# A change to a kernel

A Trainium2 kernel in Tile for eight cores. Each change is traced through the code before it is run; then its result is given, and at the end why.

## The inputs

From the reference program:

~~~python
kernel_name = 'mk_adaln_d1_jaxref_r8_597daf'
~~~

The reference program's inputs, by name, type and shape, before any split over the cores:

~~~text
L0_attn_x: bfloat16 [4, 512, 128]
L0_attn_emb_weight: bfloat16 [32, 16]
L0_attn_qkv_w: bfloat16 [3072, 128]
L0_attn_o_w: bfloat16 [128, 1024]
L0_ffn_router_w: bfloat16 [160, 128]
L0_ffn_expert_bias: bfloat16 [160]
L0_ffn_w_gate: bfloat16 [160, 64, 128]
L0_ffn_w_down: bfloat16 [160, 128, 64]
L0_ffn_w_gate_shared: bfloat16 [64, 128]
L0_ffn_w_down_shared: bfloat16 [128, 64]
L0_c: bfloat16 [4, 128]
L0_wmod: bfloat16 [128, 768]
~~~

## The kernel

This version passes the check below. Lines that stand in the diff are not repeated here, as marked.

~~~python
import numpy as np
import ml_dtypes
from concourse import mybir
import concourse.bass as bass
BF = mybir.dt.bfloat16
F32 = mybir.dt.float32
I32 = mybir.dt.int32
AF = mybir.ActivationFunctionType
OP = mybir.AluOpType
AX = mybir.AxisListType
OKSUM = 128 * 32 + 16 * 512
LOWS = [0, 1, 2, 3, 4, 5, 6, 7, 8, 12, 16, 23, 32, 46, 64, 91]
def input_shard_spec():
    return {
        "L0_attn_x": (("core_a", "core_b"), None, None),
        "L0_c": (("core_a", "core_b"), None),
    }
def _bucket(rel):
    a = abs(rel)
    b = max(k for k in range(16) if LOWS[k] <= a)
    return b + (16 if rel > 0 else 0)
def _bias_select():
    d = np.zeros((2, 32, 512), np.float32)
    for half, s in ((0, 1), (1, -1)):
        far = 31 if s > 0 else 15
        for n in range(511):
            d[half, _bucket(s * (255 - n)), n] += 1.0
            d[half, far, n] -= 1.0
    return d
def kernel(tc, ins, outs):
    nc = tc.nc
    bf16 = ml_dtypes.bfloat16
    eye = np.eye(128, dtype=np.float32)
    c_sel = nc.inline_tensor(_bias_select().astype(bf16), name="c_sel")
    c_perm = nc.inline_tensor(np.stack([np.concatenate([eye[::-1], eye], 1), np.concatenate([eye, eye[::-1]], 1)]).astype(bf16), name="c_perm")
    c_eye = nc.inline_tensor(eye.astype(bf16), name="c_eye")
    c_eye32 = nc.inline_tensor(eye, name="c_eye32")
    x = ins["L0_attn_x"]
    cv = ins["L0_c"]
    wmod = ins["L0_wmod"]
    qkv = ins["L0_attn_qkv_w"]
    o_w = ins["L0_attn_o_w"]
    emb = ins["L0_attn_emb_weight"]
    rw = ins["L0_ffn_router_w"]
    eb = ins["L0_ffn_expert_bias"]
    wg = ins["L0_ffn_w_gate"].rearrange("e i h -> (e i) h")
    wd = ins["L0_ffn_w_down"]
    wgs = ins["L0_ffn_w_gate_shared"]
# ... lines 49 to 61 stand in the diff
        pa = st_a.enter_context(tc.psum_pool(name="pa", bufs=4))
        wup = cst.tile([128, 512], BF, name="wup")
        nc.vector.memset(wup[:], 0.0)
        pe_half = nc.tensor.snap(nc.tensor.partition_id() % 2)
        xt = cst.tile([128, 4, 128], BF, name="xt")
# ... lines 67 to 73 stand in the diff
        nc.gpsimd.dma_start(out=em[:], in_=emb[:, :])
        p_half = nc.gpsimd.snap(nc.gpsimd.partition_id() % 2)
        perm = cst.tile([128, 256], BF, name="perm")
        nc.gpsimd.dma_start(out=perm[:], in_=c_perm[bass.ds(p_half, 1), :, :].rearrange("o p f -> p (o f)"))
        wm = cst.tile([128, 768], BF, name="wm")
        nc.sync.dma_start(out=wm[:], in_=wmod[:, :])
        wq = cst.tile([128, 3072], BF, name="wq")
        for j in range(3):
            nc.sync.dma_start_transpose(out=wq[:, 1024 * j:1024 * j + 1024].unsqueeze(1), in_=qkv[1024 * j:1024 * j + 1024, :])
        wgT = cst.tile([128, 10240], BF, name="wgT")
        wdD = cst.tile([128, 20480], BF, name="wdD")
        owT = cst.tile([128, 8, 128], BF, name="owT")
        rwT = cst.tile([128, 160], BF, name="rwT")
        wgsT = cst.tile([128, 64], BF, name="wgsT")
        xres = cst.tile([128, 2, 128], BF, name="xres")
        def fuse_wd(eng, k):
            o = 1 if k >= 8 else 0
            blk = wdD[64:128, 2048 * k:2048 * k + 2048].rearrange("p (k r) -> p k r", r=256)
            eng.tensor_copy(blk[:, :, o:o + 128], blk[:, :, o + 127:o + 255])
        def wd_ap(p):
            c = 256 * p + (1 if p >= 64 else 0)
            return wdD[:, c:c + 128]
        def warm(pool, tag, n):
            wps = pool.tile([128, 512], F32, name="wps", tag=tag)
            for _ in range(n):
# ... lines 99 to 109 stand in the diff
        nc.vector.memset(V[:, :, :, 64:65], 1.0)
        cex = cst.tile([128, 1], F32, name="cex")
        crec = cst.tile([128, 1], F32, name="crec")
# ... lines 113 to 122 stand in the diff
        rs1 = cst.tile([128, 4], F32, name="rs1")
        xn = cst.tile([128, 4, 128], BF, name="xn")
        hT = cst.tile([128, 512], BF, name="hT")
        hTq = cst.tile([128, 256], BF, name="hTq")
        warm(pa, "pa", 3)
        e_ps = pa.tile([16, 512], F32, name="e_ps", tag="pa")
        nc.tensor.matmul(e_ps[:], lhsT=em[:], rhs=sel[:, bass.ds(pe_half, 1), :].rearrange("p o f -> p (o f)"), start=True, stop=True)
        warm(pa, "pa", 3)
        e_sb = cst.tile([16, 512], BF, name="e_sb")
        nc.scalar.activation(cex[:], cT[:], AF.Exp, scale=-1.0)
        nc.scalar.activation(e_sb[:], e_ps[:], AF.Exp)
        nc.gpsimd.dma_start(out=e_dram[:, :], in_=e_sb[:])
        nc.vector.bn_stats(st1[:, 0, :], xt[:, 0, :])
        nc.vector.tensor_scalar(cex[:], cex[:], 1.0, None, OP.add)
        nc.vector.bn_stats(st1[:, 1, :], xt[:, 1, :])
        nc.vector.reciprocal(crec[:], cex[:])
        nc.vector.bn_stats(st1[:, 2, :], xt[:, 2, :])
# ... lines 140 to 150 stand in the diff
                nc.tensor.matmul(modc_ps[:, n:n + 1], lhsT=wm[:, 128 * j:128 * j + 128], rhs=schl[:, z:z + 1], start=(z == 0), stop=(z == 1))
        warm(pa, "pa", 1)
        nmr = cst.tile([128, 1], F32, name="nmr")
        nc.vector.tensor_scalar(nmr[:], mv1[:, 3, 0:1], rs1[:, 3:4], -1.0, OP.mult, OP.mult)
        for a in range(3):
            nc.vector.tensor_scalar(xn[:, a, :], xt[:, a, :], mv1[:, a, 0:1], rs1[:, a:a + 1], OP.subtract, OP.mult)
        nc.scalar.activation(xn[:, 3, :], xt[:, 3, :], AF.Identity, scale=rs1[:, 3:4], bias=nmr[:])
        nc.vector.tensor_add(modc[:], modc_ps[:], madd[:])
        hq_ps = pa.tile([128, 256], F32, name="hq_ps", tag="pa")
        h_ps = [pa.tile([128, 256], F32, name=f"h_ps{z}", tag="pa") for z in range(2)]
        for a in range(4):
            xa = xn[:, bass.ds(pe_half * (3 - 2 * a) + a, 1), :].rearrange("p o d -> p (o d)")
            if a < 2:
                nc.tensor.matmul(hq_ps[:, 128 * a:128 * a + 128], lhsT=xa, rhs=perm[:, 128:256], start=True, stop=True)
            nc.tensor.matmul(h_ps[a // 2][:, 128 * (a % 2):128 * (a % 2) + 128], lhsT=xa, rhs=perm[:, 0:128], start=True, stop=True)
        warm(big, "big", 2)
# ... lines 167 to 177 stand in the diff
        nc.sync.dma_start(out=idn32[:], in_=c_eye32[:, :])
        ebias = cst.tile([1, 160], BF, name="ebias")
# ... lines 180 to 280 stand in the diff
        selx = cst.tile([32, 32, 64], BF, name="selx")
# ... lines 282 to 559 stand in the diff
                            nc.vector.tensor_add(sf[:, 128 * a:128 * a + 128], sf[:, 128 * a:128 * a + 128], B[:, o:o + 128])
                        mxr = wrk.tile([128, 1], F32, name="mxr")
# ... lines 562 to 568 stand in the diff
                        for a in range(4):
                            nc.tensor.transpose(tp_ps[:, 128 * a:128 * a + 128], pf[:, 128 * a:128 * a + 128], idn[:])
                        nc.vector.tensor_copy(pf[:, 512:1024], tp_ps[:])
# ... lines 572 to 587 stand in the diff
~~~

## The check

Each version is built for the chip and then run in the instruction-level simulator with its race detector on. The run must end, and the outputs must be finite and agree with the reference within bounds. A version can fail by a data race, a semaphore race, a deadlock, NaN or inf, wrong values, a read of memory that it has not written, or a refusal by the build. The simulator fills memory that was never written with NaN and refuses most reads of bytes that still belong to an earlier tile. Tile gives a tile its slot at its first write; tiles of one tag take their slots in the order in which the code first writes them, while other ready work may be reordered; a deadlock over slots is found when the kernel is built. The race detector takes semaphore waits and drains, with what follows from them, as order. Queue order serves between TensorE's matmuls and transposes, except in the row-tile case below; on another engine it does not order a compute instruction's write after an earlier compute instruction's read, whatever the distance. It also counts as data races, when nothing orders them, two engines on one PSUM bank and 32-partition quadrant, reads included; two matmuls from different row tiles of one tiling mode into one bank and quadrant; and two Pool instructions in which different Q7 cores both read or both write the same 16 partitions, the cores being counted from each operand's start partition. A wait on an engine's compute instruction covers its earlier compute instructions. Most reads of SBUF or PSUM bytes last written under another tensor's name are refused, padding included.

## Change 1, to the kernel above

~~~diff
--- before.py
+++ after.py
@@ -49,13 +49,15 @@
     wds = ins["L0_ffn_w_down_shared"]
     b_dram = nc.dram_tensor("b_scr", [16, 512], F32)
     e_dram = nc.dram_tensor("e_scr", [16, 512], BF)
-    c_dram = nc.dram_tensor("c_scr", [128, 256], BF)
+    c_dram = [nc.dram_tensor(f"c_scr{t}", [128, 128], BF) for t in range(2)]
     from contextlib import ExitStack
     ET = mybir.EngineType
     with ExitStack() as st:
         cst = st.enter_context(tc.sbuf_pool(name="cst", bufs=1))
-        wrk = st.enter_context(tc.sbuf_pool(name="wrk", bufs=2))
-        rng = st.enter_context(tc.sbuf_pool(name="rng", bufs=14))
+        wrk = st.enter_context(tc.sbuf_pool(name="wrk", bufs=3))
+        prg = st.enter_context(tc.sbuf_pool(name="prg", bufs=5))
+        srg = st.enter_context(tc.sbuf_pool(name="srg", bufs=20))
+        crg = st.enter_context(tc.sbuf_pool(name="crg", bufs=3))
         big = st.enter_context(tc.psum_pool(name="big", bufs=2))
         st.enter_context(tc.manual_schedule(engines={ET.PE, ET.Activation, ET.DVE, ET.Pool, ET.SP}))
         st_a = ExitStack()
@@ -67,7 +69,7 @@
         nc.sync.dma_start(out=xt[:], in_=x[0].rearrange("(a p) d -> p a d", p=128))
         cT = cst.tile([128, 1], BF, name="cT")
         nc.scalar.dma_start(out=cT[:], in_=cv.rearrange("o d -> d o"))
-        nc.scalar.preload_act_table_set("natural_log_exp_and_others")
+        nc.scalar.preload_act_table_set("exp_and_others")
         sel = cst.tile([32, 2, 512], BF, name="sel")
         nc.gpsimd.dma_start(out=sel[:], in_=c_sel.rearrange("o p f -> p o f"))
         em = cst.tile([32, 16], BF, name="em")
@@ -99,11 +101,11 @@
                 nc.tensor.matmul(wps[:], lhsT=wup[:, 0:128], rhs=wup[:], start=True, stop=True)
         one_k = cst.tile([1, 128], BF, name="one_k")
         one_c = cst.tile([128, 1], F32, name="one_c")
-        eps = cst.tile([128, 1], F32, name="eps")
         madd = cst.tile([128, 4], F32, name="madd")
         V = cst.tile([128, 4, 16, 65], BF, name="V")
-        nc.vector.memset(eps[:], 1e-5)
         nc.vector.memset(one_k[:], 1.0)
+        nhalf = cst.tile([128, 4], F32, name="nhalf")
+        nc.vector.memset(nhalf[:], -0.5)
         nc.vector.memset(one_c[:], 1.0)
         nc.vector.memset(madd[:], 0.0)
         nc.vector.memset(madd[:, 1::2], 1.0)
@@ -113,10 +115,8 @@
         sc32 = cst.tile([128, 1], F32, name="sc32")
         schl = cst.tile([128, 2], BF, name="schl")
         schl_b = cst.tile([128, 2, 128], BF, name="schl_b")
-        modg = cst.tile([128, 2, 128], F32, name="modg")
         gsgn = cst.tile([128, 2, 128], F32, name="gsgn")
         gate = cst.tile([128, 2, 128], F32, name="gate")
-        gmag = cst.tile([128, 2, 128], F32, name="gmag")
         modc = cst.tile([128, 4], F32, name="modc")
         st1 = cst.tile([128, 4, 6], F32, name="st1")
         mv1 = cst.tile([128, 4, 2], F32, name="mv1")
@@ -140,11 +140,11 @@
         nc.vector.tensor_mul(sc32[:], cT[:], crec[:])
         nc.vector.bn_stats(st1[:, 3, :], xt[:, 3, :])
         nc.vector.tensor_copy(schl[:, 0:1], sc32[:])
+        nc.vector.tensor_sub(schl[:, 1:2], sc32[:], schl[:, 0:1])
         for a in range(4):
             nc.vector.bn_aggr(mv1[:, a, :], st1[:, a, :])
-        nc.vector.tensor_sub(schl[:, 1:2], sc32[:], schl[:, 0:1])
-        nc.scalar.activation(rs1[:], mv1[:, :, 1], AF.Ln, bias=eps[:])
-        nc.scalar.activation(rs1[:], rs1[:], AF.Exp, scale=-0.5)
+        nc.gpsimd.tensor_scalar(rs1[:], mv1[:, :, 1], 1e-5, None, OP.add)
+        nc.gpsimd.tensor_tensor(rs1[:], rs1[:], nhalf[:], OP.pow)
         modc_ps = pa.tile([128, 4], F32, name="modc_ps", tag="pa")
         for n, j in enumerate((0, 1, 3, 4)):
             for z in range(2):
@@ -167,11 +167,6 @@
         nc.scalar.activation(hTq[:], hq_ps[:], AF.Identity, scale=modc[:, 1:2], bias=modc[:, 0:1])
         for z in range(2):
             nc.vector.tensor_scalar(hT[:, 256 * z:256 * z + 256], h_ps[z][:], modc[:, 1:2], modc[:, 0:1], OP.mult, OP.add)
-        E = cst.tile([128, 16, 384], BF, name="E")
-        base = e_dram[:, :]
-        for g in range(4):
-            src = bass.AP(base.tensor, 4 * g * 512, [[1, 128], [512, 4], [1, 384]])
-            nc.sync.dma_start(out=E[:, 4 * g:4 * g + 4, :], in_=src)
         idn = cst.tile([128, 128], BF, name="idn")
         nc.sync.dma_start(out=idn[:], in_=c_eye[:, :])
         idn32 = cst.tile([128, 128], F32, name="idn32")
@@ -180,101 +175,97 @@
         nc.sync.dma_start(out=ebias[:], in_=eb[:].unsqueeze(0))
         wds_n = cst.tile([128, 64], BF, name="wds_n")
         nc.sync.dma_start(out=wds_n[:], in_=wds[:, :])
-        s_half = nc.sync.snap(nc.sync.partition_id() % 2)
-        nc.sync.dma_start(out=xres[:], in_=x[0, bass.ds(s_half * 256, 256), :].rearrange("(p t) d -> p t d", t=2))
         nc.sync.dma_start_transpose(out=owT[:], in_=o_w[:, :])
         nc.sync.dma_start_transpose(out=rwT[:].unsqueeze(1), in_=rw[:, :])
         nc.sync.dma_start_transpose(out=wgsT[:].unsqueeze(1), in_=wgs[:, :])
+        s_half = nc.sync.snap(nc.sync.partition_id() % 2)
+        E = cst.tile([128, 16, 384], BF, name="E")
+        base = e_dram[:, :]
+        for g in range(4):
+            src = bass.AP(base.tensor, 4 * g * 512, [[1, 128], [512, 4], [1, 384]])
+            nc.sync.dma_start(out=E[:, 4 * g:4 * g + 4, :], in_=src)
         for q in range(4):
             nc.sync.dma_start_transpose(out=wgT[:, 2560 * q:2560 * q + 2560].unsqueeze(1), in_=wg[2560 * q:2560 * q + 2560, :])
+        for t in range(2):
+            nc.sync.dma_start(out=xres[:, t, :], in_=x[0, bass.ds(s_half * (384 - 256 * t) + 128 * t, 128), :])
         wd_flat = wd[:, :, :]
-        WCH = [0, 32, 64, 96, 128, 160]
-        for q in range(5):
-            r0 = 128 * WCH[q] - (q == 4)
-            nr = 128 * (WCH[q + 1] - WCH[q])
+        def load_wd(q):
+            r0 = 4096 * q - (q == 4)
             nc.sync.dma_start_transpose(
-                out=wdD[:, 128 * WCH[q]:128 * WCH[q + 1]].unsqueeze(1),
-                in_=bass.AP(wd_flat.tensor, 64 * r0, [[64, nr], [1, 128]]))
+                out=wdD[:, 4096 * q:4096 * q + 4096].unsqueeze(1),
+                in_=bass.AP(wd_flat.tensor, 64 * r0, [[64, 4096], [1, 128]]))
+        load_wd(0)
+        load_wd(1)
         QT = cst.tile([128, 8, 256], BF, name="QT")
         KT = cst.tile([128, 8, 512], BF, name="KT")
-        aT = cst.tile([128, 8, 256], BF, name="aT")
+        aT = cst.tile([128, 8, 2, 128], BF, name="aT")
         rec = cst.tile([128, 8, 2, 2, 1], F32, name="rec")
-        Pt, Av, As, Tp = {}, {}, {}, {}
+        Pt, Av, As, Tp, Sp = {}, {}, {}, {}, {}
+        ORD = [(1, 0, 2, 3), (2, 1, 0, 3)]
         def evac(eng, out, in_):
             if eng is nc.scalar:
                 nc.scalar.activation(out, in_, AF.Copy)
             else:
                 eng.tensor_copy(out, in_)
-        Qp = {}
         def proj_q(p, eng=nc.vector):
             q_ps = pa.tile([128, 256], F32, name="q_ps", tag="pa")
             nc.tensor.matmul(q_ps[:], lhsT=wq[:, 128 * p:128 * p + 128], rhs=hTq[:], start=True, stop=True)
-            Qp[p] = q_ps
-            if eng is not None:
-                evac(eng, QT[:, p, :], q_ps[:])
+            evac(eng, QT[:, p, :], q_ps[:])
         def proj_k(p):
-            if p == 0:
-                for z in range(2):
-                    k_ps = pa.tile([128, 256], F32, name="k_ps", tag="pa")
-                    nc.tensor.matmul(k_ps[:], lhsT=wq[:, 1024:1152], rhs=hT[:, 256 * z:256 * z + 256], start=True, stop=True)
-                    nc.vector.tensor_copy(KT[:, 0, 256 * z:256 * z + 256], k_ps[:])
-                    if z == 0:
-                        scores(0, 0)
-                return
             k_ps = pa.tile([128, 512], F32, name="k_ps", tag="pa")
             nc.tensor.matmul(k_ps[:], lhsT=wq[:, 1024 + 128 * p:1024 + 128 * p + 128], rhs=hT[:], start=True, stop=True)
             nc.vector.tensor_copy(KT[:, p, :], k_ps[:])
-        def proj_v(a, g, pool, tag, eng):
-            v_ps = pool.tile([128, 8, 64], F32, name="v_ps", tag=tag)
+        def proj_v(a, g, eng):
+            v_ps = pa.tile([128, 8, 64], F32, name="v_ps", tag="pa")
             nc.tensor.matmul(v_ps[:], lhsT=hT[:, 128 * a:128 * a + 128], rhs=wq[:, 2048 + 512 * g:2048 + 512 * g + 512], start=True, stop=True)
-            if eng is nc.scalar:
-                nc.scalar.activation(V[:, a, 8 * g:8 * g + 8, 0:64], v_ps[:], AF.Copy)
-            else:
-                eng.tensor_copy(V[:, a, 8 * g:8 * g + 8, 0:64], v_ps[:])
-        def scores(p, c):
-            if c == 0:
-                Pt[p] = rng.tile([128, 2, 4, 256], BF, name="P", tag="r4")
-            s_ps = big.tile([128, 2, 2, 256], F32, name="s_ps", tag="big")
-            for a in range(2):
-                ka = 2 * c + a
+            evac(eng, V[:, a, 8 * g:8 * g + 8, 0:64], v_ps[:])
+        def scores(i, slots=range(4)):
+            t, p = divmod(i, 8)
+            if i not in Sp:
+                Sp[i] = big.tile([128, 2, 4, 128], F32, name="s_ps", tag="big")
+                Pt[i] = prg.tile([128, 2, 4, 128], BF, name="P", tag="p2")
+            for s_ in slots:
+                ka = ORD[t][s_]
                 for h in range(2):
                     nc.tensor.matmul(
-                        s_ps[:, h, a, :],
+                        Sp[i][:, h, s_, :],
                         lhsT=KT[64 * h:64 * h + 64, p, 128 * ka:128 * ka + 128],
-                        rhs=QT[64 * h:64 * h + 64, p, :], start=True, stop=True)
-            nc.scalar.activation(Pt[p][:, :, 2 * c:2 * c + 2, :], s_ps[:], AF.Exp, scale=0.125)
-        def emul0(p):
-            P = Pt[p]
-            Eb = E[:, 2 * p:2 * p + 2, :]
-            nc.gpsimd.tensor_mul(P[:, :, 1, :], P[:, :, 1, :], Eb[:, :, 0:256])
-            nc.vector.tensor_mul(P[:, :, 0, :], P[:, :, 0, :], Eb[:, :, 128:384])
-        def emul2(p):
-            P = Pt[p]
-            nc.vector.tensor_mul(P[:, :, 2, 128:256], P[:, :, 2, 128:256], E[:, 2 * p:2 * p + 2, 0:128])
-        def av_mm(p):
-            P = Pt[p]
-            av = pa.tile([128, 2, 2, 65], F32, name="av", tag="pa")
-            Av[p] = av
-            for qt in range(2):
-                for h in range(2):
-                    for n, a in enumerate((3, 0, 2, 1)):
-                        nc.tensor.matmul(av[:, qt, h, :], lhsT=P[:, h, a, 128 * qt:128 * qt + 128], rhs=V[:, a, 2 * p + h, :], start=(n == 0), stop=(n == 3))
-        def norm(p):
-            av = Av[p]
-            nc.vector.reciprocal(rec[:, p], av[:, :, :, 64:65])
-            As[p] = wrk.tile([128, 2, 2, 64], BF, name="a_sb")
-            nc.vector.tensor_mul(As[p][:], av[:, :, :, 0:64], rec[:, p].to_broadcast([128, 2, 2, 64]))
-        def transp_mm(p, a_sb, pool=None):
+                        rhs=QT[64 * h:64 * h + 64, p, 128 * t:128 * t + 128], start=True, stop=True)
+        def expo(i, a=0, b=4):
+            nc.scalar.activation(Pt[i][:, :, a:b, :], Sp[i][:, :, a:b, :], AF.Exp, scale=0.125)
+        def emul(i):
+            t, p = divmod(i, 8)
+            P = Pt[i]
+            Eb = E[:, 2 * p:2 * p + 2, :].rearrange("p h (s q) -> p h s q", q=128)
+            if t == 0:
+                nc.gpsimd.tensor_mul(P[:, :, 0:2, :], P[:, :, 0:2, :], Eb[:, :, 0:2, :])
+            else:
+                nc.gpsimd.tensor_mul(P[:, :, 0, :], P[:, :, 0, :], Eb[:, :, 0, :])
+                nc.vector.tensor_mul(P[:, :, 1:3, :], P[:, :, 1:3, :], Eb[:, :, 1:3, :])
+        def av_mm(i):
+            t, p = divmod(i, 8)
+            P = Pt[i]
+            av = pa.tile([128, 2, 65], F32, name="av", tag="pa")
+            Av[i] = av
+            for h in range(2):
+                for n, s_ in enumerate((3, 2, 1, 0)):
+                    nc.tensor.matmul(av[:, h, :], lhsT=P[:, h, s_, :], rhs=V[:, ORD[t][s_], 2 * p + h, :], start=(n == 0), stop=(n == 3))
+        def norm(i):
+            t, p = divmod(i, 8)
+            av = Av[i]
+            nc.vector.reciprocal(rec[:, p, t], av[:, :, 64:65])
+            As[i] = wrk.tile([128, 2, 64], BF, name="a_sb")
+            nc.vector.tensor_mul(As[i][:], av[:, :, 0:64], rec[:, p, t].to_broadcast([128, 2, 64]))
+        def transp_mm(i, a_sb, pool=None):
             if pool is None:
-                t_ps = pa.tile([128, 256], F32, name="t_ps", tag="pa")
+                t_ps = pa.tile([128, 128], F32, name="t_ps", tag="pa")
             else:
-                t_ps = pool.tile([128, 256], F32, name="t_ps", tag="ps")
-            for i in range(2):
-                src = a_sb[:, bass.ds(pe_half * (1 - 2 * i) + i, 1), :, :].rearrange("p o h d -> p (o h d)")
-                nc.tensor.matmul(t_ps[:, 128 * i:128 * i + 128], lhsT=src, rhs=perm[:, 128:256], start=True, stop=True)
-            Tp[p] = t_ps
-        def transp_evac(p, eng):
-            evac(eng, aT[:, p, :], Tp[p][:])
+                t_ps = pool.tile([128, 128], F32, name="t_ps", tag="ps")
+            nc.tensor.matmul(t_ps[:], lhsT=a_sb[:].rearrange("p h d -> p (h d)"), rhs=perm[:, 128:256], start=True, stop=True)
+            Tp[i] = t_ps
+        def transp_evac(i, eng):
+            t, p = divmod(i, 8)
+            evac(eng, aT[:, p, t, :], Tp[i][:])
         rga = cst.tile([128, 128], F32, name="rga")
         xdg = cst.tile([128, 2, 128], F32, name="xdg")
         rw32 = cst.tile([128, 160], F32, name="rw32")
@@ -282,278 +273,287 @@
         wdsT = cst.tile([64, 128], BF, name="wdsT")
         cntE = cst.tile([16, 1], F32, name="cntE")
         ejk = cst.tile([16, 512], BF, name="ejk")
+        lok = cst.tile([128, 32], F32, name="lok")
+        cnt = cst.tile([128, 1], F32, name="cnt")
+        okf = cst.tile([1, 1], I32, name="okf")
+        att, xps, lgp, cbp, acc, Su, Ct = {}, {}, {}, {}, {}, {}, {}
+        def gates():
+            modg_ps = pa.tile([128, 2, 128], F32, name="modg_ps", tag="pa")
+            for n, j in enumerate((2, 5)):
+                for z in range(2):
+                    nc.tensor.matmul(modg_ps[:, n, :], lhsT=schl_b[:, z, :], rhs=wm[:, 128 * j:128 * j + 128], start=(z == 0), stop=(z == 1))
+            nc.vector.tensor_scalar(gsgn[:], modg_ps[:], 0.0, -0.5, OP.is_ge, OP.add)
+            nc.vector.tensor_copy(gate[:], modg_ps[:])
+            nc.vector.scalar_tensor_tensor(gate[:], gate[:], -1.0, gate[:], OP.mult, OP.max)
+            nc.vector.scalar_tensor_tensor(gate[:], gate[:], 0.5, gsgn[:], OP.max, OP.mult)
         def aside(i):
-            if i == 0:
-                nc.gpsimd.tensor_copy(schl_b[:], schl[:].unsqueeze(2).to_broadcast([128, 2, 128]))
-                modg_ps = pa.tile([128, 2, 128], F32, name="modg_ps", tag="pa")
-                for n, j in enumerate((2, 5)):
-                    for z in range(2):
-                        nc.tensor.matmul(modg_ps[:, n, :], lhsT=schl_b[:, z, :], rhs=wm[:, 128 * j:128 * j + 128], start=(z == 0), stop=(z == 1))
-                nc.scalar.activation(modg[:], modg_ps[:], AF.Copy)
             if i == 1:
-                nc.gpsimd.tensor_scalar(gsgn[:], modg[:], 0.0, 2.0, OP.is_ge, OP.mult)
-            if i == 2:
-                nc.gpsimd.tensor_scalar(gsgn[:], gsgn[:], -1.0, None, OP.add)
-            if i == 3:
-                nc.gpsimd.tensor_mul(gmag[:], modg[:], gsgn[:])
-            if i == 4:
-                nc.gpsimd.tensor_scalar(gmag[:], gmag[:], 0.25, None, OP.max)
-            if i == 5:
-                nc.scalar.activation(rga[:], gmag[:, 0, :], AF.Ln)
-                nc.scalar.activation(rga[:], rga[:], AF.Exp, scale=-1.0)
-                nc.gpsimd.tensor_mul(gate[:], gmag[:], gsgn[:])
+                gates()
+            if i == 9:
                 nc.gpsimd.tensor_copy(rw32[:], rwT[:])
-            if i == 6:
-                nc.gpsimd.tensor_mul(rga[:], rga[:], gsgn[:, 0, :])
-                nc.gpsimd.tensor_mul(xdg[:], xres[:], rga[:].unsqueeze(1).to_broadcast([128, 2, 128]))
                 ds_ps = pa.tile([64, 128], BF, name="ds_ps", tag="pa")
                 nc.tensor.transpose(ds_ps[:], wds_n[:], idn[:])
                 nc.vector.tensor_copy(wdsT[:], ds_ps[:])
-                nc.vector.tensor_scalar(ejk[:], e_sb[:], 1e-10, None, OP.is_ge)
-                nc.vector.scalar_tensor_tensor(ejk[:], e_sb[:], 1e10, ejk[:], OP.is_le, OP.mult, accum_out=cntE[:])
-        lok = cst.tile([128, 32], F32, name="lok")
-        cnt = cst.tile([128, 1], F32, name="cnt")
-        okf = cst.tile([1, 1], I32, name="okf")
-        okp = []
-        def range_check(i):
-            recf = rec[:].rearrange("p a b c o -> p (a b c o)")
-            if i == 0:
-                nc.vector.tensor_scalar(lok[:], recf, 1e-30, None, OP.is_ge)
-                nc.vector.scalar_tensor_tensor(lok[:], recf, 1e20, lok[:], OP.is_le, OP.mult, accum_out=cnt[:])
-            else:
-                ok_ps = pa.tile([1, 1], F32, name="ok_ps", tag="pa")
-                nc.tensor.matmul(ok_ps[:], lhsT=cnt[:], rhs=one_c[:], start=True, stop=False)
-                nc.tensor.matmul(ok_ps[:], lhsT=cntE[:], rhs=one_c[0:16, :], start=False, stop=True)
-                nc.vector.tensor_copy(okf[:], ok_ps[:])
-        att = {}
-        def oproj(t, ps):
-            if t not in att:
-                att[t] = big.tile([128, 128], F32, name=f"att{t}", tag="big")
-                nc.tensor.matmul(att[t][:], lhsT=idn32[:], rhs=xdg[:, t, :], start=True, stop=False)
-            for p in ps:
-                nc.tensor.matmul(att[t][:], lhsT=aT[:, p, t::2], rhs=owT[:, p, :], start=False, stop=(p == 7))
-        late_q = set()
-        proj_q(0, nc.scalar)
-        proj_k(0)
-        proj_v(0, 0, pa, "pa", nc.scalar)
-        scores(0, 1)
-        proj_q(1)
-        proj_k(1)
-        proj_v(1, 0, pa, "pa", nc.scalar)
-        for p in range(8):
-            if p == 7:
-                emul0(7)
-            if p >= 1:
-                emul2(p - 1)
-                if 2 <= p + 1 < 8 and p + 1 in late_q:
-                    evac(nc.vector, QT[:, p + 1, :], Qp[p + 1][:])
-                av_mm(p - 1)
-                norm(p - 1)
-            if p < 7:
-                emul0(p)
-                scores(p + 1, 0)
-            if 1 <= p < 7:
-                transp_mm(p - 1, As[p - 1])
-                transp_evac(p - 1, nc.vector if p < 6 else nc.scalar)
-            if p < 6:
-                proj_k(p + 2)
-            if p < 7:
-                scores(p + 1, 1)
-            if p == 0:
-                proj_v(2, 0, pa, "pa", nc.vector)
-                proj_v(3, 0, pa, "pa", nc.scalar)
-            if 1 <= p < 5:
-                proj_v(p - 1, 1, pa, "pa", nc.scalar)
-            if p < 6:
-                late_q.add(p + 2)
-                proj_q(p + 2, None)
-            if p < 7:
-                aside(p)
-        emul2(7)
-        oproj(0, range(6))
-        transp_mm(6, As[6])
-        transp_evac(6, nc.scalar)
-        av_mm(7)
-        norm(7)
-        range_check(0)
-        oproj(0, [6])
-        oproj(1, range(7))
-        transp_mm(7, As[7])
-        range_check(1)
-        transp_evac(7, nc.scalar)
-        oproj(0, [7])
-        oproj(1, [7])
-        for k in range(10):
-            fuse_wd(nc.gpsimd, k)
-        for k in range(2):
-            nc.gpsimd.tensor_copy(selx[:, 16 * k:16 * k + 16, :], idn[0:32, 16 * k:16 * k + 16].unsqueeze(2).to_broadcast([32, 16, 64]))
-        st_a.close()
-        avp = st.enter_context(tc.psum_pool(name="avp", bufs=2))
-        psp = st.enter_context(tc.psum_pool(name="psp", bufs=2))
+            if i == 7:
+                nc.vector.reciprocal(rga[:], gate[:, 0, :])
+                nc.gpsimd.tensor_mul(xdg[:], xres[:], rga[:].unsqueeze(1).to_broadcast([128, 2, 128]))
+            if i in (10, 11):
+                k = i - 10
+                nc.gpsimd.tensor_copy(selx[:, 16 * k:16 * k + 16, :], idn[0:32, 16 * k:16 * k + 16].unsqueeze(2).to_broadcast([32, 16, 64]))
         x1 = cst.tile([128, 2, 128], F32, name="x1")
         st2 = cst.tile([128, 2, 6], F32, name="st2")
         mv2 = cst.tile([128, 2, 2], F32, name="mv2")
         rs2 = cst.tile([128, 2], F32, name="rs2")
         xn2 = cst.tile([128, 2, 128], F32, name="xn2")
-        xc2 = cst.tile([128, 2, 128], F32, name="xc2")
-        hhi = cst.tile([128, 256], BF, name="hhi")
-        hfu = cst.tile([128, 256], F32, name="hfu")
-        pex = cst.tile([128, 2, 160], F32, name="pex")
+        hhi = cst.tile([128, 2, 128], BF, name="hhi")
+        hfu = cst.tile([128, 2, 128], F32, name="hfu")
         prb = cst.tile([128, 2, 160], F32, name="prb")
         prz = cst.tile([128, 2, 160], F32, name="prz")
+        msk = cst.tile([128, 2, 160], F32, name="msk")
         mx8 = cst.tile([128, 2, 8], F32, name="mx8")
         sm = cst.tile([128, 2], F32, name="sm")
         rsm = cst.tile([128, 2], F32, name="rsm")
         cmb = cst.tile([128, 2, 160], BF, name="cmb")
-        cbT = cst.tile([128, 256], BF, name="cbT")
-        cb0 = cst.tile([32, 256], BF, name="cb0")
-        ssh = cst.tile([64, 256], BF, name="ssh")
+        cbT = cst.tile([128, 2, 128], BF, name="cbT")
+        cb0 = cst.tile([32, 2, 128], BF, name="cb0")
+        ssh = cst.tile([64, 2, 128], BF, name="ssh")
         xsh = cst.tile([128, 2, 128], F32, name="xsh")
         yt = cst.tile([128, 2, 128], F32, name="yt")
         NS = 16
-        def tail(first, yout):
-            if first:
-                warm(avp, "av", 8)
+        mode = ["pa"]
+        def ptile(shape, dt, name):
+            if mode[0] == "pa":
+                return pa.tile(shape, dt, name=name, tag="pa")
+            return psp.tile(shape, dt, name=name, tag="ps")
+        def oproj(t, ps):
+            if t not in att:
+                att[t] = ptile([128, 128], F32, f"att{t}")
+                nc.tensor.matmul(att[t][:], lhsT=idn32[:], rhs=xdg[:, t, :], start=True, stop=False)
+            for p in ps:
+                nc.tensor.matmul(att[t][:], lhsT=aT[:, p, t, :], rhs=owT[:, p, :], start=False, stop=(p == 7))
+        def x1_stage(t):
+            nc.vector.tensor_mul(x1[:, t, :], att[t][:], gate[:, 0, :])
+            nc.vector.bn_stats(st2[:, t, :], x1[:, t, :])
+            nc.vector.bn_aggr(mv2[:, t, :], st2[:, t, :])
+            nc.gpsimd.tensor_scalar(rs2[:, t:t + 1], mv2[:, t, 1:2], 1e-5, None, OP.add)
+            nc.gpsimd.tensor_tensor(rs2[:, t:t + 1], rs2[:, t:t + 1], nhalf[:, 0:1], OP.pow)
+            nc.vector.tensor_scalar(xn2[:, t, :], x1[:, t, :], mv2[:, t, 0:1], rs2[:, t:t + 1], OP.subtract, OP.mult)
+        def x2_mm(t):
+            xps[t] = ptile([128, 128], F32, f"x2_ps{t}")
+            nc.tensor.transpose(xps[t][:], xn2[:, t, :], idn32[:])
+        def x2_evac(t):
+            nc.vector.tensor_scalar(hfu[:, t, :], xps[t][:], modc[:, 3:4], modc[:, 2:3], OP.mult, OP.add)
+            nc.vector.tensor_copy(hhi[:, t, :], hfu[:, t, :])
+        def lg_mm(t):
+            lgp[t] = ptile([128, 160], F32, f"lg_ps{t}")
+            nc.tensor.matmul(lgp[t][:], lhsT=one_k[:], rhs=ebias[:], start=True, stop=False)
+            nc.tensor.matmul(lgp[t][:], lhsT=hfu[:, t, :], rhs=rw32[:], start=False, stop=True)
+        def lg_post(t):
+            nc.vector.max(mx8[:, t, :], lgp[t][:])
+            nc.vector.match_replace(prz[:, t, :], mx8[:, t, :], lgp[t][:], -3.0e38)
+            nc.gpsimd.tensor_scalar(msk[:, t, :], prz[:, t, :], -2.9e38, None, OP.is_le)
+            nc.scalar.activation(prb[:, t, :], lgp[t][:], AF.Tanh, scale=0.5)
+        def cmb_stage(t):
+            nc.vector.scalar_tensor_tensor(cmb[:, t, :], prb[:, t, :], 1.0, msk[:, t, :], OP.add, OP.mult, accum_out=sm[:, t:t + 1])
+            cbp[t] = ptile([128, 2, 128], BF, f"cb_ps{t}")
+            nc.tensor.transpose(cbp[t][:, 0, :], cmb[:, t, 2 * NS:160], idn[:])
+            nc.tensor.transpose(cbp[t][0:32, 1, :], cmb[:, t, 0:2 * NS], idn[:])
+        def cb_evac(t):
+            nc.vector.tensor_copy(cbT[:, t, :], cbp[t][:, 0, :])
+            nc.gpsimd.dma_start(out=bass.AP(c_dram[t][:, :].tensor, 0, [[128, 64], [8192, 2], [1, 128]]), in_=cbT[:, t, :])
+            nc.vector.tensor_copy(cb0[:, t, :], cbp[t][0:32, 1, :])
+        def fetch(t, c):
+            C = crg.tile([128, 16, 128], BF, name="C", tag="c4")
+            Ct[t, c] = C
+            for par in range(2):
+                src = bass.AP(c_dram[t][:, :].tensor, par * 8192 + (c - 1) * 2048, [[0, 64], [128, 16], [1, 128]])
+                nc.sync.dma_start(out=C[64 * par:64 * par + 64, :, :], in_=src)
+        def up(t, g):
+            S = srg.tile([128, 8, 128], BF, name="S", tag="s2")
+            Su[t, g] = S
+            u_ps = big.tile([128, 8, 128], F32, name="u_ps", tag="big")
+            for j in range(8):
+                p = 8 * g + j
+                nc.tensor.matmul(u_ps[:, j, :], lhsT=wgT[:, 128 * p:128 * p + 128], rhs=hhi[:, t, :], start=True, stop=True)
+            nc.scalar.activation(S[:], u_ps[:], AF.Silu)
+        def weigh(t, g):
+            S = Su[t, g]
+            if 8 * g < NS:
+                for z in range(2):
+                    cs_ps = psp.tile([128, 4, 128], F32, name="cs_ps", tag="ps")
+                    for j in range(4):
+                        p = 8 * g + 4 * z + j
+                        nc.tensor.matmul(cs_ps[:, j, :], lhsT=selx[:, 2 * p:2 * p + 2, :], rhs=cb0[:, t, :], start=True, stop=True)
+                    nc.vector.tensor_mul(S[:, 4 * z:4 * z + 4, :], S[:, 4 * z:4 * z + 4, :], cs_ps[:])
             else:
-                att.clear()
-                for t in range(2):
-                    oproj(t, range(8))
-            for t in range(2):
-                nc.vector.tensor_mul(x1[:, t, :], att[t][:], gate[:, 0, :])
-            for t in range(2):
-                nc.vector.bn_stats(st2[:, t, :], x1[:, t, :])
-            for t in range(2):
-                nc.vector.bn_aggr(mv2[:, t, :], st2[:, t, :])
-            nc.scalar.activation(rs2[:], mv2[:, :, 1], AF.Ln, bias=eps[:])
-            nc.scalar.activation(rs2[:], rs2[:], AF.Exp, scale=-0.5)
-            for t in range(2):
-                nc.vector.tensor_scalar(xc2[:, t, :], x1[:, t, :], mv2[:, t, 0:1], None, OP.subtract)
-            nc.vector.tensor_scalar(xn2[:, 0, :], xc2[:, 0, :], rs2[:, 0:1], None, OP.mult)
-            nc.scalar.activation(xn2[:, 1, :], xc2[:, 1, :], AF.Copy, scale=rs2[:, 1:2])
-            x2_ps = [psp.tile([128, 128], F32, name=f"x2_ps{t}", tag="ps") for t in range(2)]
-            for t in range(2):
-                nc.tensor.transpose(x2_ps[t][:], xn2[:, t, :], idn32[:])
-            lg_ps = [avp.tile([128, 160], F32, name=f"lg_ps{t}", tag="av") for t in range(2)]
-            for t in range(2):
-                nc.tensor.matmul(lg_ps[t][:], lhsT=one_k[:], rhs=ebias[:], start=True, stop=False)
-            def sl(t):
-                return slice(128 * t, 128 * t + 128)
-            nc.vector.tensor_scalar(hfu[:, sl(0)], x2_ps[0][:], modc[:, 3:4], modc[:, 2:3], OP.mult, OP.add)
-            nc.scalar.activation(hfu[:, sl(1)], x2_ps[1][:], AF.Identity, scale=modc[:, 3:4], bias=modc[:, 2:3])
-            nc.vector.tensor_copy(hhi[:], hfu[:])
-            for t in range(2):
-                nc.tensor.matmul(lg_ps[t][:], lhsT=hfu[:, sl(t)], rhs=rw32[:], start=False, stop=True)
-            nc.vector.max(mx8[:, 0, :], lg_ps[0][:])
-            nc.vector.match_replace(prz[:, 0, :], mx8[:, 0, :], lg_ps[0][:], -3.0e38)
-            for t in (1, 0):
-                nc.scalar.activation(pex[:, t, :], lg_ps[t][:], AF.Tanh, scale=0.5)
-            nc.vector.max(mx8[:, 1, :], lg_ps[1][:])
-            nc.vector.match_replace(prz[:, 1, :], mx8[:, 1, :], lg_ps[1][:], -3.0e38)
-            nc.scalar.activation(prb[:], pex[:], AF.Identity, bias=one_c[:])
-            St, Ct, Up = [], {}, {}
-            cbase = c_dram[:, :]
-            def up(n):
-                if n % 2 == 0:
-                    St.append(rng.tile([128, 8, 256], BF, name="S", tag="r4"))
-                u_ps = big.tile([128, 4, 256], F32, name="u_ps", tag="big")
-                for j in range(4):
-                    p = 4 * n + j
-                    nc.tensor.matmul(u_ps[:, j, :], lhsT=wgT[:, 128 * p:128 * p + 128], rhs=hhi[:], start=True, stop=True)
-                nc.scalar.activation(St[n // 2][:, 4 * (n % 2):4 * (n % 2) + 4, :], u_ps[:], AF.Silu)
-            up(0)
-            up(1)
-            sh_ps = psp.tile([64, 256], F32, name="sh_ps", tag="ps")
+                o = 8 * (g % 2)
+                nc.vector.tensor_mul(S[:], S[:], Ct[t, g // 2][:, o:o + 8, :])
+        def down(t, g):
+            if g == 0:
+                acc[t] = avp.tile([128, 128], F32, name=f"acc{t}", tag="av")
+            for j in range(8):
+                p = 8 * g + j
+                nc.tensor.matmul(acc[t][:], lhsT=Su[t, g][:, j, :], rhs=wd_ap(p), start=(p == 0), stop=(p == 79))
+        sps = {}
+        def shared_up():
+            sh_ps = psp.tile([64, 2, 128], F32, name="sh_ps", tag="ps")
             nc.tensor.matmul(sh_ps[:], lhsT=wgsT[:], rhs=hhi[:], start=True, stop=True)
             nc.scalar.activation(ssh[:], sh_ps[:], AF.Silu)
-            cb_ps = psp.tile([128, 2, 256], BF, name="cb_ps", tag="ps")
+        def shared_down():
+            sps[0] = psp.tile([128, 2, 128], F32, name="os_ps", tag="ps")
             for t in range(2):
-                nc.vector.scalar_tensor_tensor(cmb[:, t, :], prz[:, t, :], -2.9e38, prb[:, t, :], OP.is_le, OP.mult, accum_out=sm[:, t:t + 1])
-                nc.tensor.transpose(cb_ps[:, 0, sl(t)], cmb[:, t, 32:160], idn[:])
-                nc.tensor.transpose(cb_ps[0:32, 1, sl(t)], cmb[:, t, 0:32], idn[:])
-            up(2)
-            up(3)
-            nc.vector.tensor_copy(cbT[:], cb_ps[:, 0, :])
-            nc.sync.dma_start(out=c_dram[:, :], in_=cbT[:])
-            nc.vector.tensor_copy(cb0[:], cb_ps[0:32, 1, :])
-            acc = [None, None]
-            Cs = {}
-            def select(n):
-                for z in range(2):
-                    p = 4 * n + 2 * z
-                    cs_ps = psp.tile([128, 2, 256], F32, name="cs_ps", tag="ps")
-                    for j in range(2):
-                        nc.tensor.matmul(cs_ps[:, j, :], lhsT=selx[:, 2 * (p + j):2 * (p + j) + 2, :], rhs=cb0[:], start=True, stop=True)
-                    o = 4 * (n % 2) + 2 * z
-                    S = St[n // 2]
-                    nc.vector.tensor_mul(S[:, o:o + 2, :], S[:, o:o + 2, :], cs_ps[:])
-            def mult(n):
-                S = St[n // 2]
-                o = 4 * (n % 2)
-                nc.vector.tensor_mul(S[:, o:o + 4, :], S[:, o:o + 4, :], Ct[n // 2][:, o:o + 4, :])
-            def down(n):
-                if n == 0:
-                    for t in range(2):
-                        acc[t] = avp.tile([128, 128], F32, name=f"acc{t}", tag="av")
-                S = St[n // 2]
-                o = 4 * (n % 2)
-                for j in range(4):
-                    p = 4 * n + j
-                    for t in range(2):
-                        nc.tensor.matmul(acc[t][:], lhsT=S[:, o + j, sl(t)], rhs=wd_ap(p), start=(p == 0), stop=(p == 79))
-            def fetch(g):
-                C = rng.tile([128, 8, 256], BF, name="C", tag="r4")
-                Ct[g] = C
-                for par in range(2):
-                    src = bass.AP(cbase.tensor, (16 * g + par - 2 * NS) * 256, [[0, 64], [512, 8], [1, 256]])
-                    nc.sync.dma_start(out=C[64 * par:64 * par + 64, :, :], in_=src)
-            for g in range(NS // 8, 10):
-                fetch(g)
-            order = "s0 s1 Y u4 d0 s2 u5 d1 s3 u6 d2 u7 d3 u8 u9 u10 Z".split()
-            for n in range(11, 20):
-                order += [f"d{n - 7}", f"u{n}"]
-            order += [f"d{n}" for n in range(13, 20)]
-            for o in order:
-                if o == "Y":
-                    os_ps = psp.tile([128, 2, 128], F32, name="os_ps", tag="ps")
-                    for t in range(2):
-                        nc.tensor.matmul(os_ps[:, t, :], lhsT=ssh[:, sl(t)], rhs=wdsT[:], start=True, stop=True)
-                elif o == "Z":
-                    nc.vector.tensor_mul(xsh[:], os_ps[:], gate[:, 1:2, :].to_broadcast([128, 2, 128]))
-                    nc.gpsimd.tensor_add(xsh[:], xsh[:], x1[:])
-                    nc.vector.tensor_scalar(rsm[:], sm[:], 2e-9, 0.4, OP.add, OP.mult)
-                    nc.vector.reciprocal(rsm[:], rsm[:])
-                elif o[0] == "u":
-                    up(int(o[1:]))
-                elif o[0] == "s":
-                    select(int(o[1:]))
-                else:
-                    n = int(o[1:])
-                    if 4 * n >= NS:
-                        mult(n)
-                    down(n)
-            for t in range(2):
-                nc.vector.scalar_tensor_tensor(yt[:, t, :], acc[t][:], rsm[:, t:t + 1], gate[:, 1, :], OP.mult, OP.mult)
-            nc.vector.tensor_add(yout[:], yt[:], xsh[:])
+                nc.tensor.matmul(sps[0][:, t, :], lhsT=ssh[:, t, :], rhs=wdsT[:], start=True, stop=True)
+        def shared_add():
+            nc.vector.tensor_mul(xsh[:], sps[0][:], gate[:, 1:2, :].to_broadcast([128, 2, 128]))
+            nc.gpsimd.tensor_add(xsh[:], xsh[:], x1[:])
+            nc.vector.tensor_scalar(rsm[:], sm[:], 2e-9, 0.4, OP.add, OP.mult)
+            nc.vector.reciprocal(rsm[:], rsm[:])
+        def finish(t, yout):
+            nc.vector.scalar_tensor_tensor(yt[:, t, :], acc[t][:], rsm[:, t:t + 1], gate[:, 1, :], OP.mult, OP.mult)
+            nc.vector.tensor_add(yout[:, t, :], yt[:, t, :], xsh[:, t, :])
+        def range_check(k):
+            if k == 0:
+                nc.vector.tensor_scalar(ejk[:], e_sb[:], 1e-10, None, OP.is_ge)
+                nc.vector.scalar_tensor_tensor(ejk[:], e_sb[:], 1e10, ejk[:], OP.is_le, OP.mult, accum_out=cntE[:])
+                recf = rec[:].rearrange("p a b c o -> p (a b c o)")
+                nc.vector.tensor_scalar(lok[:], recf, 1e-30, None, OP.is_ge)
+                nc.vector.scalar_tensor_tensor(lok[:], recf, 1e20, lok[:], OP.is_le, OP.mult, accum_out=cnt[:])
+            else:
+                ok_ps = psp.tile([1, 1], F32, name="ok_ps", tag="ps")
+                nc.tensor.matmul(ok_ps[:], lhsT=cnt[:], rhs=one_c[:], start=True, stop=False)
+                nc.tensor.matmul(ok_ps[:], lhsT=cntE[:], rhs=one_c[0:16, :], start=False, stop=True)
+                nc.vector.tensor_copy(okf[:], ok_ps[:])
+        proj_q(0, nc.scalar)
+        proj_k(0)
+        scores(0, (0, 1))
+        scores(0, (2, 3))
+        expo(0, 0, 2)
+        expo(0, 2, 4)
+        proj_q(1)
+        proj_k(1)
+        proj_v(0, 0, nc.scalar)
+        proj_v(1, 0, nc.scalar)
+        nc.gpsimd.tensor_scalar(schl_b[:], schl[:].unsqueeze(2).to_broadcast([128, 2, 128]), 2.0, None, OP.mult)
+        emul(0)
+        for i in range(16):
+            if i > 0:
+                expo(i)
+            if i + 1 < 16:
+                scores(i + 1)
+            if i >= 3:
+                transp_evac(i - 3, nc.vector)
+            if i < 6:
+                proj_k(i + 2)
+                proj_q(i + 2)
+            if i == 0:
+                proj_v(2, 0, nc.vector)
+                proj_v(3, 0, nc.scalar)
+            if 1 <= i < 5:
+                proj_v(i - 1, 1, nc.scalar)
+            if i == 9:
+                oproj(0, range(6))
+            if i >= 1:
+                av_mm(i - 1)
+                norm(i - 1)
+            if i >= 2:
+                transp_mm(i - 2, As[i - 2])
+            if i > 0:
+                emul(i)
+            aside(i)
+            if i == 10:
+                oproj(0, [6, 7])
+                x1_stage(0)
+            if i == 11:
+                x2_mm(0)
+                x2_evac(0)
+            if i == 12:
+                lg_mm(0)
+                lg_post(0)
+            if i == 13:
+                cmb_stage(0)
+            if i == 14:
+                cb_evac(0)
+        A, B = 0, 1
+        nc.scalar.preload_act_table_set("silu_and_others")
+        transp_evac(13, nc.vector)
+        transp_mm(14, As[14])
+        up(A, 0)
+        av_mm(15)
+        norm(15)
+        transp_evac(14, nc.vector)
+        up(A, 1)
+        oproj(1, range(7))
+        transp_mm(15, As[15])
+        transp_evac(15, nc.vector)
+        oproj(1, [7])
+        x1_stage(1)
+        st_a.close()
+        avp = st.enter_context(tc.psum_pool(name="avp", bufs=2))
+        psp = st.enter_context(tc.psum_pool(name="psp", bufs=2))
+        mode[0] = "psp"
         y = cst.tile([128, 2, 128], BF, name="y")
         y2 = cst.tile([128, 2, 128], BF, name="y2")
-        tail(True, y)
+        for k in range(10):
+            fuse_wd(nc.gpsimd, k)
+        fetch(A, 1)
+        load_wd(2)
+        fetch(A, 2)
+        x2_mm(1)
+        x2_evac(1)
+        up(A, 2)
+        lg_mm(1)
+        weigh(A, 0)
+        lg_post(1)
+        up(A, 3)
+        down(A, 0)
+        cmb_stage(1)
+        weigh(A, 1)
+        cb_evac(1)
+        up(A, 4)
+        down(A, 1)
+        fetch(B, 1)
+        load_wd(3)
+        fetch(A, 3)
+        fetch(B, 2)
+        load_wd(4)
+        fetch(A, 4)
+        fetch(B, 3)
+        fetch(B, 4)
+        ups = [(A, 5), (B, 0), (B, 1), (B, 2), (B, 3), (A, 6), (A, 7), (B, 4), (B, 5), (A, 8), (A, 9), (B, 6), (B, 7), (B, 8), (B, 9)]
+        downs = [(A, 2), (A, 3), (B, 0), (B, 1), (A, 4), (A, 5), (B, 2), (B, 3), (A, 6), (A, 7), (B, 4), (B, 5), (A, 8), (A, 9), (B, 6), (B, 7), (B, 8), (B, 9)]
+        for n in range(18):
+            if n < 15:
+                up(*ups[n])
+            if n == 1:
+                shared_up()
+            if n == 4:
+                shared_down()
+                range_check(0)
+            if n == 6:
+                shared_add()
+                range_check(1)
+            weigh(*downs[n])
+            down(*downs[n])
+            if downs[n] == (A, 9):
+                finish(A, y)
+        finish(B, y)
         okv = nc.values_load(okf[0:1, 0:1], min_val=0, max_val=16384)
         with tc.If(okv < OKSUM):
             eb_ps = psp.tile([16, 512], F32, name="eb_ps", tag="ps")
             nc.tensor.matmul(eb_ps[:], lhsT=em[:], rhs=sel[:, bass.ds(pe_half, 1), :].rearrange("p o f -> p (o f)"), start=True, stop=True)
-            eb_sb = rng.tile([16, 1024], F32, name="eb_sb", tag="r4")
+            eb_sb = prg.tile([16, 512], F32, name="eb_sb", tag="p2")
             nc.vector.tensor_copy(eb_sb[:, 0:512], eb_ps[:])
             nc.sync.dma_start(out=b_dram[:, :], in_=eb_sb[:, 0:512])
             bbase = b_dram[:, :]
             for p in range(8):
-                a_sb = wrk.tile([128, 2, 2, 64], BF, name="a_sb")
+                a_sb = [wrk.tile([128, 2, 64], BF, name="a_sb") for _ in range(2)]
                 for h in range(2):
-                    B = rng.tile([128, 1024], F32, name="B", tag="r4")
+                    B = prg.tile([128, 512], F32, name="B", tag="p2")
                     nc.sync.dma_start(out=B[:, 0:384], in_=bass.AP(bbase.tensor, (2 * p + h) * 512, [[1, 128], [1, 384]]))
                     for qt in range(2):
                         f_ps = psp.tile([128, 512], F32, name="f_ps", tag="ps")
                         nc.tensor.matmul(f_ps[:], lhsT=QT[64 * h:64 * h + 64, p, 128 * qt:128 * qt + 128], rhs=KT[64 * h:64 * h + 64, p, :], start=True, stop=True)
-                        sf = rng.tile([128, 1024], F32, name="sf", tag="r4")
+                        sf = prg.tile([128, 512], F32, name="sf", tag="p2")
                         nc.vector.tensor_scalar(sf[:, 0:512], f_ps[:], 0.125, None, OP.mult)
                         for a in range(2 + qt):
                             o = 128 * (1 - a + qt)
@@ -562,7 +562,7 @@
                         nc.vector.reduce_max(mxr[:], sf[:, 0:512], axis=AX.X)
                         nc.vector.tensor_scalar(mxr[:], mxr[:], -1.0, None, OP.mult)
                         lsum = wrk.tile([128, 1], F32, name="lsum")
-                        pf = rng.tile([128, 2048], BF, name="pf", tag="r4")
+                        pf = prg.tile([128, 1024], BF, name="pf", tag="p2")
                         nc.scalar.activation(pf[:, 0:512], sf[:, 0:512], AF.Exp, bias=mxr[:], accum_out=lsum[:])
                         nc.vector.reciprocal(lsum[:], lsum[:])
                         tp_ps = psp.tile([128, 512], BF, name="tp_ps", tag="ps")
@@ -572,16 +572,38 @@
                         fo_ps = avp.tile([128, 64], F32, name="fo_ps", tag="av")
                         for a in range(4):
                             nc.tensor.matmul(fo_ps[:], lhsT=pf[:, 512 + 128 * a:640 + 128 * a], rhs=V[:, a, 2 * p + h, 0:64], start=(a == 0), stop=(a == 3))
-                        nc.vector.tensor_scalar(a_sb[:, qt, h, :], fo_ps[:], lsum[:], None, OP.mult)
-                transp_mm(p, a_sb, psp)
-                transp_evac(p, nc.vector)
-            tail(False, y2)
+                        nc.vector.tensor_scalar(a_sb[qt][:, h, :], fo_ps[:], lsum[:], None, OP.mult)
+                for qt in range(2):
+                    transp_mm(8 * qt + p, a_sb[qt], psp)
+                    transp_evac(8 * qt + p, nc.vector)
+            att.clear()
+            for t in range(2):
+                oproj(t, range(8))
+                x1_stage(t)
+                x2_mm(t)
+                x2_evac(t)
+                lg_mm(t)
+                lg_post(t)
+                cmb_stage(t)
+                cb_evac(t)
+            shared_up()
+            shared_down()
+            shared_add()
+            for t in range(2):
+                for g in range(10):
+                    if g % 2 == 0 and 8 * g >= NS:
+                        fetch(t, g // 2)
+                    up(t, g)
+                    weigh(t, g)
+                    down(t, g)
+                finish(t, y2)
             nc.gpsimd.tensor_copy(y[:], y2[:])
         every = cst.tile([128, 8, 256], BF, name="every")
         with tc.collective(replica_groups=[list(range(8))], shared_outs=[every[:]], sems=1) as cc:
             (recv,) = cc.sems
             cc.remote_dma_broadcast_einops(every[:], y[:].rearrange("p t d -> p (t d)"), remote_sem=recv, repeat="R p f -> S p R f")
             cc.wait_inc(recv, 16, acquire=[every[:]])
-        out = outs[0].rearrange("b s d -> (b s) d").rearrange("(r p t) d -> p r (t d)", r=8, p=128, t=2)
-        nc.sync.dma_start(out=out[:, 0:4], in_=every[:, 0:4, :])
-        nc.scalar.dma_start(out=out[:, 4:8], in_=every[:, 4:8, :])
+        for t in range(2):
+            for k, eng in enumerate((nc.sync, nc.scalar)):
+                dst = bass.AP(outs[0][:, :, :].tensor, 128 * (128 * t + k * (384 - 256 * t)), [[128, 128], [512 * 128, 4], [1, 128]])
+                eng.dma_start(out=dst, in_=every[:, k::2, 128 * t:128 * t + 128])
~~~

### Trace

1. The hunks in the diff's order.
- `c_dram` becomes two DRAM tensors of [128,128]; `rng` becomes `prg` (5), `srg` (20) and `crg` (3); `wrk` goes to 3.
- The activation set, `eps` and `nhalf` change; `rs1` is made on Pool by add and `pow`; `modg` and `gmag` go.
- The SP loads are reordered: `E` moves later, `xres` goes by tiles, and `load_wd(q)` becomes a function called for 0 and 1.
- Attention goes by 128-query tile `t` (`ORD`, `s_ps`, `emul`, `av`, `t_ps`, `aT`).
- The tail is split per `t` into stage functions, with `fetch`, `up`, `weigh`, `down` and new schedules; `fuse_wd` for ten k stands after `st_a.close()`.
- The fallback in `If` and the output DMAs are rewritten.

2. Attention indices. Is the bias slot right? Formerly key tile a used column 128*(1-a)+q of `E`, q running over 256. For t=0 that gives a=1 at 0 and a=0 at 128, so slots 0 and 1 of `ORD[0]=(1,0,2,3)`. For t=1 it gives a=2 at 0, a=1 at 128 and a=0 at 256, which is `(2,1,0,3)` with slots 0 to 2. `emul` multiplies exactly those, and `V[:, ORD[t][s_]]` follows. The indices agree.

3. PSUM in `scores`. Heads sit on partitions 0-63 and 64-127, so they are two row tiles. `s_ps` is [128,2,4,128] F32: 2048 bytes per h, one bank per head. The row tiles never share a bank. `big` takes 2 x 2 banks and `pa` 4, eight in all; later `avp` and `psp` take the four of `pa`.

4. Token order. For half 1, query tile 0 holds tokens 511..384, and the reversing `perm[:,128:256]` in `transp_mm` gives 384..511. `xres` for t=0 reads from `s_half*384`=384, and for t=1 from 128+128=256. The output offset 128*(128t + k*(384-256t)) gives 384 and 256 for k=1. All three agree.

5. Gates. `schl_b` holds twice `schl`, exact in bf16, so `modg_ps` is 2m; max(|2m|,0.5) times plus or minus 0.5 is max(|m|,0.25) with its sign. VectorE reads one PSUM input per instruction there and Pool none. `rga` is the reciprocal of the signed gate, as before.

6. `c_dram`. `cb_evac` writes row e at 128*(e//2)+8192*(e%2); the last element is 63*128+8192+127=16383, inside 16384. `fetch(t,4)` for par=1 starts at 8192+6144 and takes 16 rows, ending at 16383. The out pattern is [64,2,128] against [128,128]: equal counts in equal order; whether the builder asks for equal shapes is not printed.

7. Slots of `crg`. SP order is A1, A2, B1, A3, B2, A4, B3, B4. A3 waits for `weigh(A,3)` (n=1), B2 for `weigh(A,5)` (n=5), A4 for `weigh(B,3)` (n=7), B3 for `weigh(A,7)` (n=9), B4 for `weigh(B,5)` (n=11). First uses are n=8, 10, 12, 14 and 16. No cycle. `load_wd(4)` stands behind B2's wait (n=5) and is needed at n=12. `srg` has 20 slots for 20 tiles of the main path.

8. Slots of `psp`. `lg_ps1` is held over `weigh(A,0)`, whose two `cs_ps` tiles come before `lg_post(1)` on VectorE. The second `cs_ps` can take the first's slot once its multiply ends, since slots come from the free ones. The same holds for `cb_ps1` over `weigh(A,1)`. These close.

9. Slots of `pa` around i=9: `att0`, `av`, `t_ps` and `ds_ps` make four, and `ds_ps` and `av` are released by VectorE in the same trip. This closes too.

10. Now the writers of `wdD`. `load_wd(q)` writes `wdD[:, 4096*q:4096*q + 4096]` on all 128 partitions. Calls 0 and 1 write columns 0 to 8191. The printed order after that is:
- `for k in range(10): fuse_wd(nc.gpsimd, k)`
- `fetch(A, 1)`, then `load_wd(2)`, and later `load_wd(3)` and `load_wd(4)`.

`fuse_wd(k)` takes `wdD[64:128, 2048*k:2048*k+2048]` and copies columns 127..254 of each 256 onto o..o+127. For k=0 to 3 that lies below 8192 and is written. For k=4 the block is columns 8192 to 10239, which only `load_wd(2)` writes. For k=9 it is 18432 to 20479, which only `load_wd(4)` writes.

11. Could something order the later loads ahead of those copies? Dependencies follow the order in which the code gives the instructions: the copy for k=4 comes first, so `load_wd(2)` becomes a write after that read and waits for it. Pool and SP are under `manual_schedule`, and a reorder could not cross this overlap in any case. Formerly all five chunks were loaded in one loop ahead of the ten `fuse_wd`.

12. Does any earlier line fill `wdD` beyond 8191? It is a `cst` tile declared by `wdD = cst.tile([128, 20480], BF, name="wdD")`; no memset names it, and the remaining users are `wd_ap` (reads) and `fuse_wd`. So the Pool copy for k=4 reads partitions 64-127 of columns nobody has written, NaN in the simulator.

13. What follows if that read were let through? `load_wd(2)` to `load_wd(4)` overwrite the block whole, NaN included, and no later `fuse_wd` shifts partitions 64-127. `wd_ap(p)` for p from 32 up would then take unshifted columns for its upper half, so `acc` would be finite and wrong. The read comes first.

14. Weighing. Indices, banks and slot cycles close; the shape question in step 6 and `pow` on Pool stay minor doubts, to be met at the build. The read of columns 8192 and up is certain on every schedule, and it precedes the wrong sums. The forecast is a refused read of unwritten memory by `fuse_wd(nc.gpsimd, 4)`, with wrong values as the second possibility.

Verdict before the run: it reads memory that it has not written, or goes out of bounds (chance of passing: 4 in 100).

### Result

The version read memory that it had not written, or went out of bounds.

~~~text
concourse.bass_interp.WorkerFailure: Worker process crashed during simulation: 1 (exit code 1), 2 (exit code 1), 3 (exit code 1), 4 (exit code 1), 5 (exit code 1), 6 (exit code 1), 7 (exit code 1), 8 (exit code 1)
Worker 1 raised RuntimeError: Attempt to read data for sbuf tensor wdD_141 (id: 15) accessed memory that's uninitialized
(The other workers' errors are in this exception's `raised`, and on stderr.)
~~~

## Trying a fix

Steps 10 to 12 hold: the unwritten tile `wdD` (printed as `wdD_141`) in the message matches `fuse_wd(nc.gpsimd, 4)`, traced ahead of `load_wd(2)`. Copies 4 to 9 each need their own chunk loaded first; copies 0 to 3 may stay.

~~~diff
--- before.py
+++ after.py
@@ -494,5 +494,5 @@
         y = cst.tile([128, 2, 128], BF, name="y")
         y2 = cst.tile([128, 2, 128], BF, name="y2")
-        for k in range(10):
+        for k in range(4):
             fuse_wd(nc.gpsimd, k)
         fetch(A, 1)
@@ -514,7 +514,11 @@
         fetch(B, 1)
         load_wd(3)
+        for k in range(4, 8):
+            fuse_wd(nc.gpsimd, k)
         fetch(A, 3)
         fetch(B, 2)
         load_wd(4)
+        for k in range(8, 10):
+            fuse_wd(nc.gpsimd, k)
         fetch(A, 4)
         fetch(B, 3)
~~~

Every shift now follows the load of its columns and precedes the `down` that reads them. Pool waits for `load_wd(4)`, which stands behind B2's slot and `weigh(A, 5)`; that needs no later Pool work, and `cb_evac(1)` is already ahead, so no cycle appears. No tile or byte is added. What remains is a fault in the later stages, which the crash kept from running: a race, a slot problem or wrong sums. Chance of passing: 79 in 100.

The patched version passed the check.

The pass confirms that each shift now meets loaded columns, and that the order brings no deadlock or race in the simulator; the patched version was not run on a chip. The patch cures the fault and keeps the split loads. It gives up some freedom on Pool: the `tensor_add` of `shared_add` now stands behind copies 8 and 9, which wait for `load_wd(4)`. The patch's three edits, printed in two hunks, were tested only together.

## Why change 1 failed

The check refuses most reads of unwritten bytes, and an engine copy such as `fuse_wd`'s needs a write of its bytes earlier in program order, since dependencies follow that order and a load given later only waits for the copy. Before the change, one loop gave all five chunk loads ahead of the ten copies. On a chip the code would do harm too: blocks 4 to 9 would be loaded after their only shift. That chip outcome was not run.

The trace in hindsight. The forecast was right, and steps 10 to 12 decided it. Step 7 holds: `load_wd(4)` fills the columns of p 64 to 79, which `down(A, 8)`, index 12 of `downs`, is the first `down` to read. Step 10 is false in one detail: for k=8 and 9 `o` is 1, so `fuse_wd` copies columns 128 to 255 of each 256, not 127 to 254. The forecast does not turn on it. The patched version's pass settles the doubts of steps 6 and 14, the pattern shapes and `pow` on Pool, and bears out the slot cycles of steps 7 to 9. The second fault, unshifted blocks in step 13, goes with the same patch.

To carry over. When one loop of loads is split and part of it is moved later, recount for every in-place fix-up of that buffer which columns have been written by that point in program order; a fix-up left ahead of its load reads unwritten bytes and is then overwritten.
